# A change to a kernel

A Trainium2 kernel in raw Bass. Each change is traced through the code before it is run; then its result is given, and at the end why.

## The inputs

From the reference program:

~~~python
kernel_name = 'mk_macaron_d1_jaxref_r8_36e828'
_drawn_inputs = setup_inputs
def setup_inputs(seed: int=0):
    np.random.seed(seed)
    _w = jnp.asarray
    def _L0_attn_setup():
        import jax, jax.numpy as jnp
        import numpy as np
        B, N, F, H = (4, 256, 128, 16)
        DH = F // H
        SQRT_D = float(DH) ** 0.5
        key = jax.random.key(seed)
        k1, k2, k3 = jax.random.split(key, 3)
        x = jax.random.normal(k1, (B, N, F), dtype=jnp.float32)
        W_qkv = jax.random.normal(k2, (F, F), dtype=jnp.float32) * (1.0 / np.sqrt(F))
        W_o = jax.random.normal(k3, (F, F), dtype=jnp.float32) * (1.0 / np.sqrt(F))
        return {'x': x, 'W_qkv': W_qkv, 'W_o': W_o}
    _L0_attn_in = _L0_attn_setup()
    def _L0_ffn_setup():
        import jax, jax.numpy as jnp
        import numpy as np
        D, H, E, K = (128, 512, 8, 2)
        B, T = (2, 256)
        def _layernorm(x, g, b, eps=1e-05):
            mu = jnp.mean(x, axis=-1, keepdims=True)
            var = jnp.mean(jnp.square(x - mu), axis=-1, keepdims=True)
            return (x - mu) * jax.lax.rsqrt(var + eps) * g + b
        def _expert(x, g, b, W1, b1, W2, b2, Wo, bo):
            x = _layernorm(x, g, b)
            x1 = x @ W1 + b1
            x2 = jnp.clip(x @ W2 + b2, -20.0, 20.0)
            hidden = jnp.clip(x1 * (x2 * jax.nn.sigmoid(x2)), -10000.0, 10000.0)
            return jnp.clip(hidden @ Wo + bo, -10000.0, 10000.0)
        key = jax.random.key(seed)
        ks = jax.random.split(key, 6)
        s = 0.02
        return {'x': jax.random.normal(ks[0], (B, T, D), jnp.float32), 'ln_g': jnp.ones((D,), jnp.float32), 'ln_b': jnp.zeros((D,), jnp.float32), 'router_w': jax.random.normal(ks[1], (D, E), jnp.float32) * s, 'eg': jnp.ones((E, D), jnp.float32), 'eb': jnp.zeros((E, D), jnp.float32), 'W1': jax.random.normal(ks[2], (E, D, H), jnp.float32) * s, 'b1': jnp.zeros((E, H), jnp.float32), 'W2': jax.random.normal(ks[3], (E, D, H), jnp.float32) * s, 'b2': jnp.zeros((E, H), jnp.float32), 'Wo': jax.random.normal(ks[4], (E, H, D), jnp.float32) * s, 'bo': jnp.zeros((E, D), jnp.float32)}
    _L0_ffn_in = _L0_ffn_setup()
    _d = {'L0_attn_x': _L0_attn_in['x'], 'L0_attn_W_qkv': _L0_attn_in['W_qkv'], 'L0_attn_W_o': _L0_attn_in['W_o'], 'L0_ffn_ln_g': _L0_ffn_in['ln_g'], 'L0_ffn_ln_b': _L0_ffn_in['ln_b'], 'L0_ffn_router_w': _L0_ffn_in['router_w'], 'L0_ffn_eg': _L0_ffn_in['eg'], 'L0_ffn_eb': _L0_ffn_in['eb'], 'L0_ffn_W1': _L0_ffn_in['W1'], 'L0_ffn_b1': _L0_ffn_in['b1'], 'L0_ffn_W2': _L0_ffn_in['W2'], 'L0_ffn_b2': _L0_ffn_in['b2'], 'L0_ffn_Wo': _L0_ffn_in['Wo'], 'L0_ffn_bo': _L0_ffn_in['bo']}
    _x0 = _d['L0_attn_x']
    _d['L0_attn_x'] = jax.random.normal(jax.random.fold_in(jax.random.key(seed), 1), (4, 1024, 128), dtype=_x0.dtype)
    del _x0
    return _d
def setup_inputs(seed=0):
    import zlib
    import numpy as np
    out = dict(_drawn_inputs(seed))
    spreads = {'L0_ffn_ln_g': (1.0, 0.6),
     'L0_ffn_ln_b': (0.0, 0.441),
     'L0_ffn_eg': (1.0, 0.6),
     'L0_ffn_eb': (0.0, 0.8),
     'L0_ffn_b1': (0.0, 0.8),
     'L0_ffn_b2': (0.0, 0.8),
     'L0_ffn_bo': (0.0, 0.1)}
    factors = {'L0_ffn_W1': 6.827, 'L0_ffn_W2': 6.864, 'L0_ffn_Wo': 6.298}
    for name, (base, spread) in spreads.items():
        noise = np.random.default_rng([zlib.crc32(name.encode()), seed]).standard_normal(out[name].shape)
        drawn = base * np.exp(spread * noise) if base else spread * noise
        out[name] = jnp.asarray(drawn.astype(out[name].dtype))
    for name, factor in factors.items():
        out[name] = (out[name] * factor).astype(out[name].dtype)
    return out
~~~

## The kernel

This version passes the check below. Parts that the changes do not touch are left out, as marked.

~~~python
import concourse.bass as bass
from concourse import mybir
from contextlib import ExitStack
F32 = mybir.dt.float32
BF16 = mybir.dt.bfloat16
I32 = mybir.dt.int32
ALU = mybir.AluOpType
ACT = mybir.ActivationFunctionType
AX = mybir.AxisListType
class Tally:
    def __init__(self, sem):
        self.sem, self.value = sem, 0
# ... lines 13 to 19 left out
        self.place, self.emptied, self.last = {}, {}, None
        self.counts = {"act": 0, "dve": 0}
        self.before = {}
    def plan(self, name, emptier):
        assert name not in self.place, name
        self.place[name] = len(self.place) + 1
        self.before[name] = self.last
        self.counts[emptier] += 1
        self.last = self.emptied[name] = (self.by[emptier], self.counts[emptier])
# ... lines 29 to 32 left out
def build_macaron(nc, x, w_qkv, w_o, ln_g, ln_b, router_w, eg, eb, w1, b1, w2, b2, wo, bo, out):
    P = 128
    B, N, F = x.shape
    E, D, H = w1.shape
    HEADS = 16
    DH = F // HEADS
    SCALE = 1.0 / float(DH) ** 0.5
    EPS = 1e-5
    TOPK = 2
    HC = H // P
    BT = N // P
    T = B * BT
    TOKENS = B * N
    X2_LIMIT, LIMIT = 20.0, 10000.0
# ... lines 47 to 59 stand in the diff
    KROWS = MROWS + PARTS
    TEAM = 4
    TEAMS = HEADS // TEAM
    NTEAM = B * TEAMS
    HALF = N // 2
    HT = HALF // P
    OPERANDS = 3
    VS = P // TEAM
    VW = VS // 2
    PROBS = 2 * TEAM
    UNITS = 2 * BT
    UNIT = TEAM
    TURN = UNITS * UNIT
    NSCORES = NTEAM * TURN
    V, G, S, TE, Q = nc.vector, nc.gpsimd, nc.scalar, nc.tensor, nc.sync
    stack = ExitStack()
    with stack:
        def sbuf(name, shape, dt=F32, owner=stack):
            return owner.enter_context(nc.sbuf_tensor(name, shape, dt))
        def semaphore(name):
            return stack.enter_context(nc.semaphore(name))
        x_sb = sbuf("x_sb", [P, T, F])
        record = sbuf("record", [P, E, RECORD])
        ln_g_bc = sbuf("ln_g_bc", [P, F])
        ln_b_bc = sbuf("ln_b_bc", [P, F])
        router_sb = sbuf("router_sb", [P, E])
        identity = sbuf("identity", [P, P])
        before = sbuf("before", [P, P], BF16)
# ... lines 88 to 94 stand in the diff
        tiles_i = sbuf("tiles_i", [1, E], I32)
# ... lines 96 to 107 left out
        class RouteSet:
            def __init__(self, k, owner):
# ... lines 110 to 132 left out
                self.by_dve = semaphore(f"route_dve{k}")
                self.by_pool = semaphore(f"route_pool{k}")
                self.by_act = semaphore(f"route_act{k}")
                self.rows_out = [semaphore(f"rows_out{k}_{j}") for j in range(TOPK)]
        sets = [RouteSet(0, stack)]
        bank = [stack.enter_context(nc.psum_tensor(f"bank{i}", [P, 512], F32)) for i in range(4)]
# ... lines 139 to 150 stand in the diff
        filler = sbuf("filler", [P, BH, ROW], owner=first)
        first.close()
        mixing = ExitStack()
        rec = sbuf("ffn_rec", [P, SLOTS, RECORD], owner=mixing)
        block_rows = sbuf("ffn_block_rows", [P, SLOTS, BH, ROW], owner=mixing)
        block_t = sbuf("ffn_block_t", [P, 2, BLOCK], owner=mixing)
# ... lines 157 to 165 stand in the diff
        rest = xh[:, :, :].rearrange("p t f -> p (t f)")
        xh_t = attn_t = sbuf("att_xh_t", [P, N], owner=minding)
        parts = sbuf("att_parts", [P, PARTS, N], BF16, minding)
        left = sbuf("att_left", [P, OPERANDS, TEAM, N], BF16, minding)
        right = sbuf("att_right", [P, OPERANDS, TEAM, N], BF16, minding)
        values = sbuf("att_values", [P, 2, BT, HEADS, VW], owner=minding)
        neg_max = sbuf("att_neg_max", [P, 2, 2, TEAM, HT], owner=minding)
        max_rest = sbuf("att_max_rest", [TEAM * BT, P], owner=minding)
        max_parts = sbuf("att_max_parts", [TEAM * BT, 2, PARTS, P], BF16, minding)
        probs = sbuf("att_probs", [P, PROBS, HALF], owner=minding)
# ... lines 176 to 185 stand in the diff
        x_in = [semaphore(f"x_in{b}") for b in range(B)]
# ... lines 187 to 193 stand in the diff
        dve_made = semaphore("dve_made")
# ... lines 195 to 197 left out
        fold_act = semaphore("fold_act")
# ... lines 199 to 205 stand in the diff
        combined = semaphore("chunk_combined")
        hidden_ready = semaphore("hidden_ready")
# ... lines 208 to 216 stand in the diff
        blank_dve = semaphore("blank_by_dve")
# ... lines 218 to 229 left out
        exp_done = semaphore("exp_done")
        valued = semaphore("value_products")
        value_copied = semaphore("value_copied")
        out_written = semaphore("out_written")
        route_bank = [SideBank(bank[b], semaphore(f"route_full{b}"), semaphore(f"route_emptied{b}"), None)
                      for b in range(B)]
# ... lines 236 to 241 stand in the diff
        out_rows = out.rearrange("b n f -> (b n) f")
        JOBS = [(0, b, 0, BT, 0) for b in range(B)]
        JOBS += [(1, b, 0, BT, 1 + b) for b in range(B - 1)]
        JOBS += [(1, B - 1, h * HT, HT, B + h) for h in range(2)]
# ... lines 246 to 255 left out
        def by_dve(job, step):
# ... lines 257 to 299 left out
        def plan(slot, *chore):
            chores[slot].append(chore)
# ... lines 302 to 309 left out
        for i in range(NTEAM):
            b, team = divmod(i, TEAMS)
            for half in range(2):
                at = i * TURN + (half + 1) * BT * UNIT + 1
# ... lines 314 to 322 stand in the diff
                for k in range(ROUTE_STEPS):
                    plan(i * TURN + 98 + (0, 4, 7, 29, 31, 33, 37, 41, 59, 62, 66, 70, 80)[k], "route", JOBS[B + b - 1], k)
        for h in range(2):
            at = NTEAM * TURN + 18 if h else (NTEAM - 1) * TURN + BT * UNIT + 1 + 16
# ... lines 327 to 359 left out
        def sync_program():
            Q.dma_start(batch(0), batch_rows(x_rows, 0)).then_inc(x_in[0], 16)
            Q.dma_start(ln_g_bc[:, :], ln_g.unsqueeze(0).to_broadcast([P, F])).then_inc(norm_in, 16)
            Q.dma_start(ln_b_bc[:, :], ln_b.unsqueeze(0).to_broadcast([P, F])).then_inc(norm_in, 16)
            Q.dma_start(router_sb[:, :], router_w).then_inc(norm_in, 16)
            for b in range(1, B):
                Q.dma_start(batch(b), batch_rows(x_rows, b)).then_inc(x_in[b], 16)
            Q.dma_start(vec_rows[0:E, :], eg).then_inc(const_in, 16)
# ... lines 368 to 398 stand in the diff
                if job[0] == k:
                    for lane in set_of(job).rows_out:
                        Q.wait_ge(lane, scattered(job) + 16 * job[3])
            for e in range(E):
                at = Q.value_load(end_i[0:1, e:e + 1], min_val=0, max_val=E * REGION)
                Q.dma_start(rows_dram[k][bass.ds(at, BLOCK), :], filler_dram[:, :]).then_inc(filler_out[k], 16)
# ... lines 405 to 408 left out
            else:
# ... lines 410 to 415 stand in the diff
                if i == 0:
                    Q.wait_ge(filler_out[k], 16 * (E + 1))
                sync_load_rows(k, i)
                if i:
# ... lines 420 to 427 stand in the diff
            expert = Q.value_load(whose_i[0:1, 0, i:i + 1], min_val=0, max_val=E - 1)
            Q.dma_start(rec[:, i % SLOTS, :].unsqueeze(1),
                        record[:, bass.ds(expert, 1), :]).then_inc(block_in[i % SLOTS], 16)
        def sync_load_rows(k, i):
            row = Q.value_load(whose_i[0:1, 1, i:i + 1], min_val=0, max_val=E * REGION)
# ... lines 433 to 444 stand in the diff
                if i + 2 < NTEAM:
                    sync_operands(i + 2)
                for slot in range(i * TURN, (i + 1) * TURN):
# ... lines 448 to 452 left out
        def sync_chore(what, which, step):
            if what == "place" and step == 3:
# ... lines 455 to 464 stand in the diff
                Q.dma_start(q_dram[b, heads], parts[heads, :, :]).then_inc(q_out[h], 16)
# ... lines 466 to 471 left out
        def sync_operands(i):
# ... lines 473 to 478 left out
            else:
                Q.wait_ge(scored, (i - OPERANDS + 1) * TURN)
# ... lines 481 to 505 left out
        def pool_program():
            G.memset(identity[:, :], 0.0).then_inc(pool_made, 1)
            G.wait_ge(pool_made, 1)
            G.affine_select(out=identity[:, :], in_=identity[:, :], compare_op=ALU.not_equal, fill=1.0, base=0,
                            pattern=[[-1, P]], channel_multiplier=1).then_inc(pool_made, 1)
# ... lines 511 to 513 left out
            G.affine_select(out=before[:, :], in_=before[:, :], compare_op=ALU.is_gt, fill=0.0,
                            base=0, pattern=[[1, P]], channel_multiplier=-1)
# ... lines 516 to 527 stand in the diff
            pool_experts(0)
# ... lines 529 to 533 left out
            pool_experts(1)
# ... lines 535 to 540 stand in the diff
            k_ffn, b, t0, nt, _ = job
            r = set_of(job)
            src = x_sb[:, b * BT + t0:b * BT + t0 + nt, :]
            if step in (1, 6):
                G.wait_ge(*by_dve(job, SHIFTED1 if step == 1 else SHIFTED2))
                G.tensor_tensor(r.rstd[:, 0:nt], r.shifted[:, 0:nt], minus_half[:, 0:1].to_broadcast([P, nt]),
                                ALU.pow).then_inc(r.by_pool, 1)
            elif step == 2 and on_pool(job):
# ... lines 549 to 556 left out
                G.tensor_tensor(xf, xf, ln_b_bc[:, :].unsqueeze(1).to_broadcast([P, nt, F]),
                                ALU.add).then_inc(xf_by_pool, 1)
# ... lines 559 to 566 left out
            elif step == 12:
                G.wait_ge(*by_dve(job, PLACED))
                for t in range(nt):
                    for k in range(TOPK):
                        G.indirect_dma_start(rows_dram[k_ffn][:, :],
# ... lines 572 to 588 stand in the diff
            if step == 1:
                G.wait_ge(prep_dve, b + 1)
                G.tensor_tensor(r.rstd[:, 0:BT], r.shifted[:, 0:BT], minus_half[:, 0:1].to_broadcast([P, BT]),
# ... lines 592 to 598 left out
            elif step == 11 and b:
                for h in range(2):
                    G.wait_ge(*att_bank.emptied["prepare", b, 7 + 2 * h])
# ... lines 602 to 631 left out
        def scalar_route(job, step):
# ... lines 633 to 643 left out
            elif step == 10:
                S.wait_ge(*by_dve(job, LED))
# ... lines 646 to 649 left out
        def scalar_turn(k, i):
            n = k * BLOCKS + i
            S.wait_ge(turned, n + 1)
            if i >= 2:
                S.wait_ge(chunked, HC * (n - 1))
            S.copy(block_t[:, n % 2, :], turn_bank[n % 2]).then_inc(turn_copied, 1)
        def scalar_experts(k):
            if k:
                S.wait_ge(*att_bank.emptied["rows", (B - 1, 1), 2])
            else:
                S.wait_ge(fold_dve, 4)
                S.wait_ge(fold_act, 1 + E)
                for job in JOBS[:B]:
                    for lane in set_of(job).rows_out:
# ... lines 664 to 693 stand in the diff
            scalar_blank(0)
# ... lines 695 to 700 left out
            for slot in range(NSCORES):
# ... lines 702 to 705 left out
                S.activation(probs[:, slot % PROBS, :], bank[slot % 2][:, :], ACT.Exp,
                             scale=SCALE).then_inc(exp_done, 1)
# ... lines 708 to 753 left out
        def settle(instruction):
            instruction.then_inc(dve_own.sem, 1)
# ... lines 756 to 765 stand in the diff
                    vector_route(job, step)
            vector_fold()
            vector_lay_out(0)
            vector_experts(0)
# ... lines 770 to 775 stand in the diff
            bias = [record[:, :, at:at + HC] for at in (BIAS1, BIAS2)]
            for k in range(2):
# ... lines 778 to 783 stand in the diff
                            ALU.mult, ALU.add).then_inc(fold_dve, 1)
        def vector_statistics(src, nt, r):
# ... lines 786 to 791 left out
        def vector_route(job, step):
            k_ffn, b, t0, nt, _ = job
            r, side = set_of(job), side_of(job)
            src = x_sb[:, b * BT + t0:b * BT + t0 + nt, :]
            few = slice(0, nt)
            shape = [P, nt, E, E]
            theirs = r.logits[:, few, :].unsqueeze(2).to_broadcast(shape)
            mine = r.logits[:, few, :].unsqueeze(3).to_broadcast(shape)
            if step == 0:
                if k_ffn == 0:
                    V.wait_ge(x_in[b], 16)
# ... lines 803 to 863 left out
            elif step == 11:
# ... lines 865 to 885 left out
                settle(V.reciprocal(r.top[:, 1, few], r.top[:, 0, few]))
                if on_pool(job):
                    V.wait_ge(rows_by_pool, pool_jobs(job))
# ... lines 889 to 897 stand in the diff
            settle(V.tensor_tensor(end_f[:, :], total, region[0:1, :], ALU.add))
            V.tensor_copy(end_i[:, :], end_f[:, :]).then_inc(laid_out, 1)
            settle(V.tensor_scalar(tiles_f[:, :], total, float(BLOCK - 1), None, ALU.add))
# ... lines 901 to 917 left out
            V.tensor_tensor(whose[:, 1, :], whose[:, 1, :], local[:, :], ALU.add)
            settle(V.tensor_scalar(whose[:, 0, :], whose[:, 0, :], float(E - 1), None, ALU.min))
            V.tensor_copy(whose_i[:, :, :], whose[:, :, :]).then_inc(laid_out, 1)
# ... lines 921 to 926 stand in the diff
                V.wait_ge(fold_dve, 4)
                V.wait_ge(filler_made, 16)
                for job in JOBS[:B]:
# ... lines 930 to 980 stand in the diff
                vector_chore(*chore)
# ... lines 982 to 1010 left out
        def vector_chore(what, which, step):
# ... lines 1012 to 1015 left out
            elif what == "finish" and step == 2:
# ... lines 1017 to 1020 left out
                if team == 0 and b:
                    V.wait_ge(*att_bank.full(("rows", (b - 1, half), 0)))
# ... lines 1023 to 1027 left out
            elif what == "rows" and step == 3:
                b, half = which
                rows = batch(b)[:, half * HT:(half + 1) * HT, :]
                V.wait_ge(*att_bank.full(("rows", which, 2)))
                V.tensor_tensor(rows, rows, att_bank.psum[:, :].rearrange("p (t f) -> p t f", f=F),
                                ALU.add).then_inc(att_bank.by["dve"], 1)
            elif what == "prepare":
                vector_prepare(which, step)
        def vector_prepare(b, step):
# ... lines 1037 to 1043 stand in the diff
            elif step == 2 and b == 0:
                V.wait_ge(prep_pool, 1)
# ... lines 1046 to 1049 left out
            elif step == 11 and b == 0:
                for h in range(2):
                    V.wait_ge(*att_bank.emptied["prepare", b, 7 + 2 * h])
# ... lines 1053 to 1129 left out
        def tensor_turn(k, i):
            n = k * BLOCKS + i
            TE.wait_ge(block_in[i % SLOTS], 32 * block_loads(n))
            if i >= 2:
                TE.wait_ge(turn_copied, n - 1)
            for r in range(BH):
                last = TE.transpose(turn_bank[n % 2][:, r * P:(r + 1) * P], block_rows[:, i % SLOTS, r, 0:F],
                                    identity[:, :])
            last.then_inc(turned, 1)
        def tensor_experts(k):
            if k == 0:
                TE.wait_ge(fold_dve, 2)
                for job in JOBS[:B]:
                    TE.wait_ge(*route_bank[job[1]].emptied[job, "tally"])
            else:
                TE.wait_ge(att_bank.by["dve"], att_bank.counts["dve"])
                TE.wait_ge(reduced, MAX_STEPS // 2)
                TE.wait_ge(exp_done, NSCORES)
# ... lines 1148 to 1182 stand in the diff
            TE.transpose(wide[0][:, P:2 * P], o_t[:, 0, P:2 * P], identity[:, :]).then_inc(w_att_turned, 1)
# ... lines 1184 to 1332 left out
~~~

## The check

Each version is built for the chip and then run in the instruction-level simulator with its race detector on. The run must end, and the outputs must be finite and agree with the reference within bounds. A version can fail by a data race, a semaphore race, a deadlock, NaN or inf, wrong values, a read of memory that it has not written, or a refusal by the build. The simulator fills memory that was never written with NaN and refuses most reads of bytes that still belong to an earlier tile. The race detector takes semaphore waits and drains, with what follows from them, as order. Queue order serves between TensorE's matmuls and transposes, except in the row-tile case below; on another engine it does not order a compute instruction's write after an earlier compute instruction's read, whatever the distance. It also counts as data races, when nothing orders them, two engines on one PSUM bank and 32-partition quadrant, reads included; two matmuls from different row tiles of one tiling mode into one bank and quadrant; and two Pool instructions in which different Q7 cores both read or both write the same 16 partitions, the cores being counted from each operand's start partition. A wait on an engine's compute instruction covers its earlier compute instructions. Most reads of SBUF or PSUM bytes last written under another tensor's name are refused, padding included.

## Change 1, to the kernel above

~~~diff
--- before.py
+++ after.py
@@ -47,13 +47,15 @@
     W1, W2, WO = 0, H, 2 * H
     BIAS1, BIAS2, CLIP_LO, CLIP_HI = (3 * H + k * HC for k in range(4))
     BO = 3 * H + 4 * HC
-    RECORD = BO + F
-    GATE, NUMBER, ROW = F, F + 1, F + 2
+    RECORD = BO + 1
+    GATE, GOES, ROW = F, F + 1, F + 2
     BLOCK = 2 * P
     BH = BLOCK // P
     REGION = TOKENS + BLOCK
     BLOCKS = (TOPK * TOKENS - E) // BLOCK + E
     SLOTS = 6
+    YSETS = 3
+    RESULTS = TOPK * TOKENS
     PARTS = 3
     ROWS = DH * PARTS * PARTS
     MROWS = -(-ROWS // 32) * 32
@@ -88,7 +90,7 @@
         ones = sbuf("ones", [P, P], BF16)
         earlier = sbuf("earlier", [P, E, E])
         minus_half = sbuf("minus_half", [P, 1])
-        number = sbuf("number", [P, T])
+        goes = sbuf("goes", [P, T, TOPK], I32)
         region = sbuf("region", [P, E])
         block_f = sbuf("block_f", [1, BLOCKS])
         unit = sbuf("unit", [1, E])
@@ -139,12 +141,12 @@
         wide = [stack.enter_context(nc.psum_tensor(f"wide{i}", [P, 1024], F32)) for i in range(2)]
         first = ExitStack()
         sets.extend(RouteSet(k, first) for k in range(1, B))
-        VEC = 2 * E + 2 * E * HC
+        VEC = 2 * E + 2 * E * HC + E
         vec_rows = sbuf("vec_rows", [VEC, P], owner=first)
         vecs = sbuf("vecs", [P, VEC], owner=first)
         eg_col, eb_col = vecs[:, 0:E], vecs[:, E:2 * E]
-        b_col = [vecs[:, 2 * E:2 * E + E * HC], vecs[:, 2 * E + E * HC:VEC]]
-        numbering = sbuf("numbering", [P, T], I32, first)
+        b_col = [vecs[:, 2 * E + k * E * HC:2 * E + (k + 1) * E * HC] for k in range(2)]
+        bo_col = vecs[:, VEC - E:VEC]
         regions = sbuf("regions", [P, E], I32, first)
         blocks_i = sbuf("blocks_i", [1, BLOCKS], I32, first)
         spares_i = sbuf("spares_i", [P, BH], I32, first)
@@ -157,9 +159,13 @@
         x2c = sbuf("ffn_x2c", [P, 2, BLOCK], owner=mixing)
         silu = sbuf("ffn_silu", [P, 2, BLOCK], owner=mixing)
         hidden = sbuf("ffn_hidden", [P, 2, HC, BLOCK], owner=mixing)
-        y = sbuf("ffn_y", [P, 2, BH, F], owner=mixing)
-        number_i = sbuf("ffn_number_i", [P, 2, BH], I32, mixing)
+        y_t = sbuf("ffn_y_t", [P, 2, BLOCK], owner=mixing)
+        y = sbuf("ffn_y", [P, YSETS, BH, F], owner=mixing)
         mixing.close()
+        ending = ExitStack()
+        CHUNKS, CT = 2 * B, T // (2 * B)
+        last_y = sbuf("last_y", [P, CHUNKS, CT, TOPK, F], owner=ending)
+        ending.close()
         minding = ExitStack()
         xh = sbuf("att_xh", [P, BT, F], owner=minding)
         q_t = sbuf("att_q_t", [P, N], owner=minding)
@@ -176,10 +182,11 @@
         o_t = sbuf("att_o_t", [P, 2, HALF], owner=minding)
         inv_sum = sbuf("att_inv_sum", [P, HT, TEAM], owner=minding)
         attn = sbuf("att_attn", [P, BT, F], owner=minding)
+        mixed = [sbuf("att_mixed", [P, BT, F], owner=minding), xh]
         minding.close()
         rows_dram = [nc.dram_tensor(f"rows{k}_dram", [E * REGION + BLOCK, ROW], F32) for k in range(2)]
         filler_dram = nc.dram_tensor("filler_dram", [BLOCK, ROW], F32)
-        sum_dram = [nc.dram_tensor(f"sum{k}_dram", [TOKENS + BLOCK, F], F32) for k in range(2)]
+        y_dram = [nc.dram_tensor(f"y{k}_dram", [RESULTS + BLOCK, F], F32) for k in range(2)]
         q_dram = nc.dram_tensor("q_parts_dram", [B, P, PARTS, N], BF16)
         q_copies_dram = nc.dram_tensor("q_copies_dram", [B, PARTS, P, PARTS, N], BF16)
         max_dram = nc.dram_tensor("max_parts_dram", [NTEAM, 2, PARTS, TEAM, HALF], BF16)
@@ -187,7 +194,6 @@
         norm_in = semaphore("norm_and_router_in")
         const_in = semaphore("const_in")
         expert_in = [semaphore(f"expert_in{e}") for e in range(E)]
-        x_in_sum = [semaphore(f"x_into_sum{k}") for k in range(2)]
         filler_made = semaphore("filler_made")
         filler_out = [semaphore(f"filler_out{k}") for k in range(2)]
         pool_made = semaphore("pool_made")
@@ -199,7 +205,7 @@
         fold_dve = semaphore("fold_dve")
         laid_out = semaphore("laid_out")
         block_in = [semaphore(f"block_in{s}") for s in range(SLOTS)]
-        added_at = [semaphore(f"added{r}") for r in range(BH)]
+        scattered_y = [semaphore(f"y_scattered{r}") for r in range(YSETS)]
         chunked = semaphore("chunk_products")
         clipped = semaphore("chunk_clipped")
         silu_done = semaphore("silu_done")
@@ -208,9 +214,14 @@
         turned = semaphore("block_turned")
         turn_copied = semaphore("block_turn_copied")
         product = semaphore("second_product")
-        summed = semaphore("y_from_psum")
+        biased = semaphore("y_biased")
         y_clipped = semaphore("y_clipped")
+        turned_back = semaphore("y_turned_back")
         weighed = semaphore("y_weighed")
+        last_in = [semaphore(f"last_y_in{k}") for k in range(8)]
+        last_added = semaphore("last_added")
+        mixed_in = semaphore("mixed_in")
+        mixed_added = semaphore("mixed_added")
         w_att_in = semaphore("attention_weights_in")
         w_att_turned = semaphore("attention_weights_turned")
         w_att_copied = semaphore("attention_weights_copied")
@@ -236,6 +247,11 @@
         att_bank = SideBank(bank[2], semaphore("side_full"), semaphore("side_by_act"), semaphore("side_by_dve"))
         def batch_rows(tensor, b):
             return tensor[b * N:(b + 1) * N, :].rearrange("(p t) f -> p t f", p=P)
+        def results(k, b):
+            rows = y_dram[k][b * TOPK * N:(b + 1) * TOPK * N, :]
+            return rows.rearrange("(p t k) f -> p t k f", p=P, k=TOPK)
+        def y_scatters(n, r):
+            return 16 * BH * len(range(r, n, YSETS))
         def batch(b):
             return x_sb[:, b * BT:(b + 1) * BT, :]
         x_rows = x.rearrange("b n f -> (b n) f")
@@ -314,9 +330,10 @@
                 for k, wait in enumerate((1, 5, 7)):
                     plan(at + wait, "finish", (i, half), k)
                 if team == TEAMS - 1:
-                    for k, wait in enumerate((9, 10, 13, 15, 17)[:5 if half else 4]):
+                    for k, wait in enumerate((9, 10, 13, 15)):
                         plan(at + wait, "rows", (b, half), k)
             if team == 0 and b + 1 < B:
+                plan(i * TURN + 2, "mix", b + 1, 0)
                 for k, wait in enumerate((21, 23, 26, 46, 48, 50, 52, 54, 56, 58, 60, 62, 88, 90, 92, 94, 96)):
                     plan(i * TURN + wait, "prepare", b + 1, k)
             if team == 0 and b:
@@ -368,31 +385,36 @@
             Q.dma_start(vec_rows[E:2 * E, :], eb).then_inc(const_in, 16)
             Q.dma_start(vec_rows[2 * E:2 * E + E * HC, :],
                         b1.rearrange("e (c p) -> (e c) p", p=P)).then_inc(const_in, 16)
-            Q.dma_start(vec_rows[2 * E + E * HC:VEC, :],
+            Q.dma_start(vec_rows[2 * E + E * HC:2 * E + 2 * E * HC, :],
                         b2.rearrange("e (c p) -> (e c) p", p=P)).then_inc(const_in, 16)
-            Q.dma_start(record[:, :, BO:BO + F], bo.unsqueeze(0).to_broadcast([P, E, F])).then_inc(const_in, 16)
+            Q.dma_start(vec_rows[VEC - E:VEC, :], bo).then_inc(const_in, 16)
             for e in range(E):
                 Q.dma_start(record[:, e, W1:W1 + H], w1[e]).then_inc(expert_in[e], 16)
                 Q.dma_start(record[:, e, W2:W2 + H], w2[e]).then_inc(expert_in[e], 16)
                 Q.dma_start(record[:, e, WO:WO + H].rearrange("p (c d) -> p c d", d=F),
                             wo[e].rearrange("(c p) d -> p c d", p=P)).then_inc(expert_in[e], 16)
-            Q.dma_start(sum_dram[0][0:TOKENS, :], x_rows).then_inc(x_in_sum[0], 16)
-            Q.wait_ge(dve_made, 1)
+            Q.wait_ge(pool_made, 4)
             Q.dma_start(filler_dram[:, :].rearrange("(p r) c -> p r c", r=BH), filler[:, :, :]).then_inc(filler_made, 16)
             Q.wait_ge(filler_made, 16)
             for k in range(2):
                 Q.dma_start(rows_dram[k][E * REGION:E * REGION + BLOCK, :], filler_dram[:, :]).then_inc(filler_out[k], 16)
             sync_experts(0)
-            for r in range(BH):
-                Q.wait_ge(added_at[r], 16 * BLOCKS)
-            for b in range(B):
-                Q.dma_start(batch(b), batch_rows(sum_dram[0], b)).then_inc(x_in[b], 16)
+            sync_results_written(0)
             sync_attention()
             sync_experts(1)
-            for r in range(BH):
-                Q.wait_ge(added_at[r], 32 * BLOCKS)
-            Q.dma_start(out_rows, sum_dram[1][0:TOKENS, :]).then_inc(out_written, 16)
-            Q.wait_ge(out_written, 16)
+            sync_results_written(1)
+            for n in range(CHUNKS):
+                b, h = divmod(n, 2)
+                Q.dma_start(last_y[:, n, :, :, :], results(1, b)[:, h * CT:(h + 1) * CT, :, :]).then_inc(last_in[n], 16)
+            for n in range(CHUNKS):
+                b, h = divmod(n, 2)
+                Q.wait_ge(last_added, 2 * n + 2)
+                Q.dma_start(batch_rows(out_rows, b)[:, h * CT:(h + 1) * CT, :],
+                            batch(b)[:, h * CT:(h + 1) * CT, :]).then_inc(out_written, 16)
+            Q.wait_ge(out_written, 16 * CHUNKS)
+        def sync_results_written(k):
+            for r in range(YSETS):
+                Q.wait_ge(scattered_y[r], y_scatters((k + 1) * BLOCKS, r))
         def sync_experts(k):
             Q.wait_ge(laid_out, 2 * k + 1)
             for job in JOBS:
@@ -410,6 +432,7 @@
                 Q.wait_ge(valued, NTEAM * UNITS)
                 Q.wait_ge(*att_bank.emptied["rows", (B - 1, 1), 2])
                 Q.wait_ge(value_copied, 2 * NTEAM)
+                Q.wait_ge(mixed_added, 2 * B)
             for i in range(SLOTS):
                 if i == 0:
                     sync_load_record(k, i)
@@ -420,8 +443,7 @@
                     sync_load_record(k, i)
             for i in range(BLOCKS - SLOTS):
                 n = k * BLOCKS + i
-                Q.wait_ge(weighed, n + 1)
-                Q.wait_ge(product, n + 1)
+                Q.wait_ge(scattered_y[n % YSETS], y_scatters(n + 1, n % YSETS))
                 sync_load_rows(k, i + SLOTS)
                 sync_load_record(k, i + SLOTS)
         def sync_load_record(k, i):
@@ -433,12 +455,12 @@
             Q.dma_start(block_rows[:, i % SLOTS, :, :], rows_dram[k][bass.ds(row, BLOCK), :]
                         .rearrange("(p r) c -> p r c", r=BH)).then_inc(block_in[i % SLOTS], 16)
         def sync_attention():
-            Q.wait_ge(combined, HC * BLOCKS)
-            Q.wait_ge(summed, BLOCKS)
+            sync_mixed(0)
             Q.dma_start(o_t[:, 0, 0:P], w_qkv).then_inc(w_att_in, 16)
             Q.dma_start(o_t[:, 0, P:2 * P], w_o).then_inc(w_att_in, 16)
             sync_prepare(0, 12)
             sync_operands(1)
+            sync_mixed(1)
             for chore in first_chores:
                 sync_chore(*chore)
             for i in range(NTEAM):
@@ -455,10 +477,13 @@
                 sync_place(which)
             elif what == "prepare" and step == 12:
                 sync_prepare(which, step)
-            elif what == "rows" and step == 4:
-                b = which[0]
-                Q.wait_ge(*att_bank.emptied["rows", which, 2])
-                Q.dma_start(batch_rows(sum_dram[1], b), batch(b)).then_inc(x_in_sum[1], 16)
+                if which + 1 < B:
+                    sync_mixed(which + 1)
+        def sync_mixed(b):
+            if b:
+                Q.wait_ge(mixed_added, 2 * b)
+            for k in range(TOPK):
+                Q.dma_start(mixed[k][:, :, :], results(0, b)[:, :, k, :]).then_inc(mixed_in, 16)
         def sync_prepare(b, step):
             Q.wait_ge(split_done, b + 1)
             for h, heads in enumerate((slice(0, TEAM * DH), slice(TEAM * DH, P))):
@@ -516,12 +541,14 @@
             pool_settle(G.memset(earlier[:, :, :], 1.0))
             G.affine_select(out=earlier[:, :, :], in_=earlier[:, :, :], compare_op=ALU.is_gt,
                             fill=0.0, base=0, pattern=[[1, E], [-1, E]], channel_multiplier=0)
-            G.iota(numbering[:, :], pattern=[[N, B], [1, BT]], base=0, channel_multiplier=BT)
+            G.iota(goes[:, :, :], pattern=[[TOPK * N, B], [1, BT * TOPK]], base=0, channel_multiplier=BT * TOPK)
             G.iota(regions[:, :], pattern=[[REGION, E]], base=0, channel_multiplier=0)
             G.iota(blocks_i[:, :], pattern=[[1, BLOCKS]], base=0, channel_multiplier=0)
-            G.iota(spares_i[:, :], pattern=[[1, BH]], base=TOKENS, channel_multiplier=BH)
+            G.iota(spares_i[:, :], pattern=[[1, BH]], base=RESULTS, channel_multiplier=BH)
             G.memset(unit[:, :], 1.0)
             G.memset(filler[:, :, :], 0.0).then_inc(pool_made, 1)
+            G.wait_ge(pool_made, 3)
+            G.tensor_copy(filler[:, :, GOES].bitcast(I32), spares_i[:, :]).then_inc(pool_made, 1)
             for job, step in skewed():
                 if job:
                     pool_route(job, step)
@@ -535,6 +562,11 @@
         def pool_chore(what, which, step):
             if what == "prepare":
                 pool_prepare(which, step)
+            elif what == "mix":
+                G.wait_ge(mixed_in, 16 * TOPK * (which + 1))
+                for k in range(TOPK):
+                    G.wait_ge(mixed_added, 2 * which + k)
+                    G.tensor_tensor(batch(which), batch(which), mixed[k][:, :, :], ALU.add).then_inc(mixed_added, 1)
             elif what == "route":
                 pool_route(which, step)
         def pool_route(job, step):
@@ -572,17 +604,15 @@
                                              bass.IndirectOffsetOnAxis(ap=r.place_i[:, k, t:t + 1], axis=0),
                                              r.rows[:, t, k, :], None).then_inc(r.rows_out[k], 16)
         def pool_experts(k):
-            G.wait_ge(x_in_sum[k], 16 if k == 0 else 16 * B)
             for i in range(BLOCKS):
                 n = k * BLOCKS + i
                 G.wait_ge(weighed, n + 1)
-                if n:
-                    G.wait_ge(added_at[0], 16 * n)
-                    G.wait_ge(added_at[1], 16 * n)
                 for r in range(BH):
-                    G.indirect_dma_start(sum_dram[k][:, :],
-                                         bass.IndirectOffsetOnAxis(ap=number_i[:, n % 2, r:r + 1], axis=0),
-                                         y[:, n % 2, r, :], None, compute_op=ALU.add).then_inc(added_at[r], 16)
+                    G.indirect_dma_start(y_dram[k][:, :],
+                                         bass.IndirectOffsetOnAxis(
+                                             ap=block_rows[:, i % SLOTS, r, GOES:GOES + 1].bitcast(I32), axis=0),
+                                         y[:, n % YSETS, r, :], None, bounds_check=RESULTS - 1,
+                                         oob_is_err=False).then_inc(scattered_y[n % YSETS], 16)
         def pool_prepare(b, step):
             r = sets[0]
             src = batch(b)
@@ -664,30 +694,47 @@
                         S.wait_ge(lane, 16 * BT)
             scalar_turn(k, 0)
             for i in range(BLOCKS):
-                m = k * BLOCKS + i
-                for c in range(HC):
-                    n = m * HC + c
-                    S.wait_ge(clipped, n + 1)
-                    if n >= 2:
-                        S.wait_ge(combined, n - 1)
-                    S.activation(silu[:, n % 2, :], x2c[:, n % 2, :], ACT.Silu,
-                                 bias=rec[:, i % SLOTS, BIAS2 + c:BIAS2 + c + 1]).then_inc(silu_done, 1)
-                    if c == 0 and i + 1 < BLOCKS:
-                        scalar_turn(k, i + 1)
-                    if c == HC - 1 and i:
-                        scalar_weigh(k, i - 1)
+                scalar_silu(k, i, 0)
+                if i + 1 < BLOCKS:
+                    scalar_turn(k, i + 1)
+                if i >= 2:
+                    scalar_weigh(k, i - 2)
+                scalar_silu(k, i, 1)
+                scalar_silu(k, i, 2)
+                if i:
+                    scalar_bias(k, i - 1)
+                scalar_silu(k, i, 3)
+            scalar_weigh(k, BLOCKS - 2)
+            scalar_bias(k, BLOCKS - 1)
             scalar_weigh(k, BLOCKS - 1)
+        def scalar_silu(k, i, c):
+            n = (k * BLOCKS + i) * HC + c
+            S.wait_ge(clipped, n + 1)
+            if n >= 2:
+                S.wait_ge(combined, n - 1)
+            S.activation(silu[:, n % 2, :], x2c[:, n % 2, :], ACT.Silu,
+                         bias=rec[:, i % SLOTS, BIAS2 + c:BIAS2 + c + 1]).then_inc(silu_done, 1)
+        def scalar_bias(k, i):
+            n, s = k * BLOCKS + i, i % SLOTS
+            S.wait_ge(product, n + 1)
+            if n >= 2:
+                S.wait_ge(turned_back, n - 1)
+            S.activation(y_t[:, n % 2, :], y_bank[n % 2], ACT.Identity,
+                         bias=rec[:, s, BO:BO + 1]).then_inc(biased, 1)
         def scalar_weigh(k, i):
             n, s = k * BLOCKS + i, i % SLOTS
-            S.wait_ge(y_clipped, n + 1)
-            S.activation(y[:, n % 2, 0, :], y[:, n % 2, 0, :], ACT.Copy, scale=block_rows[:, s, 0, GATE:GATE + 1])
-            S.activation(y[:, n % 2, 1, :], y[:, n % 2, 1, :], ACT.Copy,
-                         scale=block_rows[:, s, 1, GATE:GATE + 1]).then_inc(weighed, 1)
+            S.wait_ge(turned_back, n + 1)
+            if n >= YSETS:
+                S.wait_ge(scattered_y[n % YSETS], y_scatters(n, n % YSETS))
+            for r in range(BH):
+                last = S.activation(y[:, n % YSETS, r, :], back_bank[n % 2][:, r * P:(r + 1) * P], ACT.Copy,
+                                    scale=block_rows[:, s, r, GATE:GATE + 1])
+            last.then_inc(weighed, 1)
         def scalar_attention():
             S.wait_ge(combined, HC * BLOCKS)
             S.wait_ge(product, BLOCKS)
-            for r in range(BH):
-                S.wait_ge(added_at[r], 16 * BLOCKS)
+            for r in range(YSETS):
+                S.wait_ge(scattered_y[r], y_scatters(BLOCKS, r))
             S.wait_ge(w_att_turned, 1)
             S.copy(wqkv_t[:, :], wide[0][:, 0:P])
             S.copy(wo_t[:, :], wide[0][:, P:2 * P]).then_inc(w_att_copied, 1)
@@ -756,10 +803,8 @@
             V.wait_ge(dve_own.sem, dve_own.up())
         def vector_program():
             V.wait_ge(pool_made, 3)
-            V.tensor_copy(number[:, :], numbering[:, :])
             V.tensor_copy(region[:, :], regions[:, :])
-            V.tensor_copy(block_f[:, :], blocks_i[:, :])
-            V.tensor_copy(filler[:, :, NUMBER], spares_i[:, :]).then_inc(dve_made, 1)
+            V.tensor_copy(block_f[:, :], blocks_i[:, :]).then_inc(dve_made, 1)
             V.wait_ge(dve_made, 1)
             for job, step in skewed():
                 if job:
@@ -770,6 +815,7 @@
             vector_attention()
             vector_lay_out(1)
             vector_experts(1)
+            vector_last_sums()
         def vector_fold():
             V.wait_ge(fold_act, 1)
             V.wait_ge(fold_pe, 1 + E)
@@ -778,6 +824,7 @@
                 V.tensor_tensor(bias[k], wide[1][:, k * 512:k * 512 + E * HC].rearrange("p (e c) -> p e c", c=HC),
                                 b_col[k].rearrange("p (e c) -> p e c", c=HC), ALU.add).then_inc(fold_dve, 1)
             V.wait_ge(fold_dve, 2)
+            V.tensor_copy(record[:, :, BO], bo_col)
             V.tensor_scalar(record[:, :, CLIP_LO:CLIP_LO + HC], bias[1], -1.0, -X2_LIMIT,
                             ALU.mult, ALU.add).then_inc(fold_dve, 1)
             V.tensor_scalar(record[:, :, CLIP_HI:CLIP_HI + HC], bias[1], -1.0, X2_LIMIT,
@@ -889,9 +936,8 @@
                 V.tensor_scalar(r.rows[:, few, 0, GATE], r.top[:, 1, few], 0.5, None, ALU.mult)
                 V.scalar_tensor_tensor(r.rows[:, few, 1, GATE], r.top[:, 1, few], 0.5, r.ratio[:, few],
                                        ALU.mult, ALU.mult)
-                V.tensor_copy(r.rows[:, few, :, NUMBER],
-                              number[:, b * BT + t0:b * BT + t0 + nt].unsqueeze(2).to_broadcast([P, nt, TOPK])
-                              ).then_inc(r.by_dve, 1)
+                V.tensor_copy(r.rows[:, few, :, GOES].bitcast(I32),
+                              goes[:, b * BT + t0:b * BT + t0 + nt, :]).then_inc(r.by_dve, 1)
         def vector_lay_out(k):
             ended = [j for j in JOBS if j[0] == k][-1]
             total = set_of(ended).counts[0:1, ended[3], :]
@@ -921,6 +967,7 @@
         chunk_bank = [bank[0], bank[1], bank[2], wide[0][:, 0:512]]
         y_bank = [bank[3][:, 0:BLOCK], wide[1][:, 0:BLOCK]]
         turn_bank = [wide[0][:, 512:512 + BLOCK], wide[1][:, 512:512 + BLOCK]]
+        back_bank = [bank[3][:, BLOCK:2 * BLOCK], wide[1][:, BLOCK:2 * BLOCK]]
         def vector_experts(k):
             if k == 0:
                 V.wait_ge(fold_act, 1 + E)
@@ -930,51 +977,61 @@
                     for lane in set_of(job).rows_out:
                         V.wait_ge(lane, 16 * BT)
             for i in range(BLOCKS):
-                m = k * BLOCKS + i
-                s = i % SLOTS
-                for c in range(HC):
-                    n = m * HC + c
-                    V.wait_ge(chunked, n + 1)
-                    if n >= 2:
-                        V.wait_ge(silu_done, n - 1)
-                    V.tensor_scalar(x2c[:, n % 2, :], chunk_bank[n % 4][:, 0:BLOCK],
-                                    rec[:, s, CLIP_LO + c:CLIP_LO + c + 1], rec[:, s, CLIP_HI + c:CLIP_HI + c + 1],
-                                    ALU.max, ALU.min).then_inc(clipped, 1)
-                    if (i, c) != (0, 0):
-                        vector_combine(n - 1, (i if c else i - 1) % SLOTS)
-                    if c == HC - 1 and i:
-                        vector_add_block(k, i - 1)
-            vector_combine((k + 1) * BLOCKS * HC - 1, (BLOCKS - 1) % SLOTS)
-            vector_add_block(k, BLOCKS - 1)
-        def vector_combine(n, s):
-            m, c = divmod(n, HC)
+                vector_clip(k, i, 0)
+                if i:
+                    vector_combine(k, i - 1, 3)
+                    vector_clip_hidden(k, i - 1)
+                vector_clip(k, i, 1)
+                vector_combine(k, i, 0)
+                vector_clip(k, i, 2)
+                vector_combine(k, i, 1)
+                vector_combine(k, i, 2)
+                if i:
+                    vector_clip_y(k, i - 1)
+                vector_clip(k, i, 3)
+            vector_combine(k, BLOCKS - 1, 3)
+            vector_clip_hidden(k, BLOCKS - 1)
+            vector_clip_y(k, BLOCKS - 1)
+        def vector_clip(k, i, c):
+            n, s = (k * BLOCKS + i) * HC + c, i % SLOTS
+            V.wait_ge(chunked, n + 1)
+            if n >= 2:
+                V.wait_ge(silu_done, n - 1)
+            V.tensor_scalar(x2c[:, n % 2, :], chunk_bank[n % 4][:, 0:BLOCK],
+                            rec[:, s, CLIP_LO + c:CLIP_LO + c + 1], rec[:, s, CLIP_HI + c:CLIP_HI + c + 1],
+                            ALU.max, ALU.min).then_inc(clipped, 1)
+        def vector_combine(k, i, c):
+            m, s = k * BLOCKS + i, i % SLOTS
+            n = m * HC + c
             V.wait_ge(silu_done, n + 1)
             if c == 0 and m >= 2:
                 V.wait_ge(product, m - 1)
             V.scalar_tensor_tensor(hidden[:, m % 2, c, :], chunk_bank[n % 4][:, BLOCK:2 * BLOCK],
                                    rec[:, s, BIAS1 + c:BIAS1 + c + 1], silu[:, n % 2, :],
                                    ALU.add, ALU.mult).then_inc(combined, 1)
-            if c == HC - 1:
-                V.wait_ge(combined, n + 1)
-                V.tensor_scalar(hidden[:, m % 2, :, :], hidden[:, m % 2, :, :], LIMIT, -LIMIT,
-                                ALU.min, ALU.max).then_inc(hidden_ready, 1)
-        def vector_add_block(k, i):
-            n, s = k * BLOCKS + i, i % SLOTS
-            mine = y[:, n % 2, :, :]
-            V.wait_ge(product, n + 1)
-            if n >= 2:
-                V.wait_ge(added_at[0], 16 * (n - 1))
-                V.wait_ge(added_at[1], 16 * (n - 1))
-            V.tensor_tensor(mine, y_bank[n % 2].rearrange("p (r f) -> p r f", f=F),
-                            rec[:, s, BO:BO + F].unsqueeze(1).to_broadcast([P, BH, F]), ALU.add).then_inc(summed, 1)
-            V.wait_ge(summed, n + 1)
-            V.tensor_scalar(mine, mine, LIMIT, -LIMIT, ALU.min, ALU.max)
-            V.tensor_copy(number_i[:, n % 2, :], block_rows[:, s, :, NUMBER]).then_inc(y_clipped, 1)
+        def vector_clip_hidden(k, i):
+            m = k * BLOCKS + i
+            V.wait_ge(combined, HC * (m + 1))
+            V.tensor_scalar(hidden[:, m % 2, :, :], hidden[:, m % 2, :, :], LIMIT, -LIMIT,
+                            ALU.min, ALU.max).then_inc(hidden_ready, 1)
+        def vector_clip_y(k, i):
+            n = k * BLOCKS + i
+            V.wait_ge(biased, n + 1)
+            V.tensor_scalar(y_t[:, n % 2, :], y_t[:, n % 2, :], LIMIT, -LIMIT,
+                            ALU.min, ALU.max).then_inc(y_clipped, 1)
+        def vector_last_sums():
+            for n in range(CHUNKS):
+                b, h = divmod(n, 2)
+                rows = batch(b)[:, h * CT:(h + 1) * CT, :]
+                V.wait_ge(last_in[n], 16)
+                for k in range(TOPK):
+                    V.tensor_tensor(rows, rows, last_y[:, n, :, k, :], ALU.add).then_inc(last_added, 1)
+                    V.wait_ge(last_added, 2 * n + k + 1)
         def vector_attention():
             V.wait_ge(product, BLOCKS)
             V.wait_ge(weighed, BLOCKS)
-            for r in range(BH):
-                V.wait_ge(added_at[r], 16 * BLOCKS)
+            for r in range(YSETS):
+                V.wait_ge(scattered_y[r], y_scatters(BLOCKS, r))
             vector_blank(0)
             V.memset(bank[3][:, :], 0.0).then_inc(blank_dve, 1)
             for chore in PREPARED:
@@ -1037,7 +1094,12 @@
             r = sets[0]
             src = batch(b)
             if step == 0:
-                V.wait_ge(x_in[b], 32)
+                if b == 0:
+                    V.wait_ge(mixed_in, 16 * TOPK)
+                    for k in range(TOPK):
+                        V.tensor_tensor(src, src, mixed[k][:, :, :], ALU.add).then_inc(mixed_added, 1)
+                        V.wait_ge(mixed_added, k + 1)
+                V.wait_ge(mixed_added, 2 * b + 2)
                 vector_statistics(src, BT, r)
                 V.tensor_scalar(r.shifted[:, :], r.mean_var[:, :, 1], 1.0, EPS,
                                 ALU.mult, ALU.add).then_inc(prep_dve, 1)
@@ -1148,35 +1210,51 @@
                 TE.wait_ge(att_bank.by["act"], att_bank.counts["act"])
             tensor_turn(k, 0)
             for i in range(BLOCKS):
-                m, s = k * BLOCKS + i, i % SLOTS
-                TE.wait_ge(turn_copied, m + 1)
-                for c in range(HC):
-                    n = m * HC + c
-                    both = chunk_bank[n % 4]
-                    if n >= 4:
-                        TE.wait_ge(combined, n - 3)
-                    TE.matmul(both[:, 0:BLOCK], rec[:, s, W2 + c * P:W2 + (c + 1) * P], block_t[:, m % 2, :],
-                              start=True, stop=True)
-                    TE.matmul(both[:, BLOCK:2 * BLOCK], rec[:, s, W1 + c * P:W1 + (c + 1) * P], block_t[:, m % 2, :],
-                              start=True, stop=True).then_inc(chunked, 1)
-                    if c == 0 and i + 1 < BLOCKS:
-                        tensor_turn(k, i + 1)
-                    if c == HC - 1 and i:
-                        tensor_second(k, i - 1)
+                TE.wait_ge(turn_copied, k * BLOCKS + i + 1)
+                tensor_chunk(k, i, 0)
+                if i >= 2:
+                    tensor_turn_back(k, i - 2)
+                if i + 1 < BLOCKS:
+                    tensor_turn(k, i + 1)
+                tensor_chunk(k, i, 1)
+                tensor_chunk(k, i, 2)
+                if i:
+                    tensor_second(k, i - 1)
+                tensor_chunk(k, i, 3)
+            tensor_turn_back(k, BLOCKS - 2)
             tensor_second(k, BLOCKS - 1)
+            tensor_turn_back(k, BLOCKS - 1)
+        def tensor_chunk(k, i, c):
+            m, s = k * BLOCKS + i, i % SLOTS
+            n = m * HC + c
+            both = chunk_bank[n % 4]
+            if n >= 4:
+                TE.wait_ge(combined, n - 3)
+            TE.matmul(both[:, 0:BLOCK], rec[:, s, W2 + c * P:W2 + (c + 1) * P], block_t[:, m % 2, :],
+                      start=True, stop=True)
+            TE.matmul(both[:, BLOCK:2 * BLOCK], rec[:, s, W1 + c * P:W1 + (c + 1) * P], block_t[:, m % 2, :],
+                      start=True, stop=True).then_inc(chunked, 1)
         def tensor_second(k, i):
             n, s = k * BLOCKS + i, i % SLOTS
             TE.wait_ge(hidden_ready, n + 1)
             if n >= 2:
-                TE.wait_ge(summed, n - 1)
+                TE.wait_ge(biased, n - 1)
+            for c in range(HC):
+                last = TE.matmul(y_bank[n % 2], rec[:, s, WO + c * F:WO + (c + 1) * F], hidden[:, n % 2, c, :],
+                                 start=(c == 0), stop=(c == HC - 1))
+            last.then_inc(product, 1)
+        def tensor_turn_back(k, i):
+            n = k * BLOCKS + i
+            TE.wait_ge(y_clipped, n + 1)
+            if n >= 2:
+                TE.wait_ge(weighed, n - 1)
             for r in range(BH):
-                for c in range(HC):
-                    last = TE.matmul(y_bank[n % 2][:, r * F:(r + 1) * F], hidden[:, n % 2, c, r * P:(r + 1) * P],
-                                     rec[:, s, WO + c * F:WO + (c + 1) * F], start=(c == 0), stop=(c == HC - 1))
-            last.then_inc(product, 1)
+                last = TE.transpose(back_bank[n % 2][:, r * P:(r + 1) * P], y_t[:, n % 2, r * P:(r + 1) * P],
+                                    identity[:, :])
+            last.then_inc(turned_back, 1)
         def tensor_attention():
             TE.wait_ge(w_att_in, 32)
-            TE.wait_ge(summed, BLOCKS)
+            TE.wait_ge(weighed, BLOCKS)
             TE.wait_ge(combined, HC * BLOCKS)
             TE.wait_ge(turn_copied, BLOCKS)
             TE.transpose(wide[0][:, 0:P], o_t[:, 0, 0:P], identity[:, :])
~~~

### Trace

1. Hunks in order.
   - Constants: `RECORD = BO + 1`; `GOES` replaces `NUMBER`; `YSETS = 3`, `RESULTS` = 8192.
   - `goes` [P,32,2] int32 replaces `number`.
   - `VEC` grows by E, with `bo_col`; `numbering` goes.
   - `y_t`, three-set `y`, `last_y`, `mixed` (the second entry is `xh`), `y_dram`.
   - Semaphores `scattered_y`, `biased`, `turned_back`, `last_in`, `last_added`, `mixed_in`, `mixed_added` come; `added_at`, `summed`, `x_in_sum` go.
   - Plan: "rows" step 4 goes, "mix" comes.
   - Sync, Pool, Scalar, Vector and Tensor programs are rewritten to match, with `back_bank` in the upper halves of `bank[3]` and `wide[1]`'s first bank.

2. Constants and bias column. VEC = 16 + 64 + 8 = 88 rows, within 128 partitions. `const_in` still gets five DMAs. `vec_rows[VEC - E:VEC, :]` takes bo [8,128], so `bo_col` is [F, E]. `V.tensor_copy(record[:, :, BO], bo_col)` stands after `V.wait_ge(fold_act, 1)`, as `b_col`'s read does, and before the third `fold_dve` increment, so a wait for 4 covers it. The transposing lines are left out; `vecs` is sized by VEC.

3. Do destination indices match result rows? The iota gives 2048b + 16p + (2t+k). `results` views batch b as "(p t k)", row 2048b + 16p + 2t + k. Equal, and every row 0..8191 is named once. All values stay below 2^24, so even a copy through fp32 would be exact. DVE reads `goes` after `pool_made` 3, whose memset follows the iota.

4. Filler. Pool waits for 3, copies `spares_i` (8192..8447) over the memset column, and increments to 4; Sync waits for 4. `bounds_check=RESULTS - 1` with `oob_is_err=False` drops these rows, so repeated filler indices do not meet in DRAM. The index bits sit in an fp32 column as tiny denormals and only DMAs move them; the turn reads `0:F`.

5. Scatter semaphores. BLOCKS = 31 + 8 = 39. Block n adds 32 to `scattered_y[n % 3]`. Can block n+3's increments satisfy a wait meant for block n? For n = 0, block 3's scatter needs `weighed` 4, and `scalar_weigh` for 3 first waits `y_scatters(3, 0)` = 32, block 0's full count. So no. The same line guards `y`'s reuse. Sync waits `y_scatters(n + 1, ...)` before refilling slot `i % SLOTS`, covering the offsets and gates in `block_rows`, and through `weighed` every `rec` reader of that block.

6. Expert loop, middle trip i.
   - PE: chunk 0, back(i-2), turn(i+1), chunks 1 and 2, second(i-1), chunk 3.
   - DVE: clip 0, combine(i-1,3), clip_hidden(i-1), clip 1, combine 0, clip 2, combines 1 and 2, clip_y(i-1), clip 3.
   - Act: silu 0, turn(i+1), weigh(i-2), silu 1 and 2, bias(i-1), silu 3.
   
   Does anything wait in a circle? Second(i-1) needs hidden_ready(i-1), issued after combine(i-1,3), which waits for silu(i-1,3) from the previous trip and stands behind clip 0, whose chunk 0 PE issues before second(i-1). Bias(i-1) then needs that product; clip_y needs bias; clip 3 needs chunk 3, free after combine(i-1,3). Silu 3 needs combine(i,1), before clip_y. Back(i-2) needs clip_y from trip i-1. First trips skip back and weigh below i = 2. The tail runs back(37), second(38), back(38) against weigh(37), bias(38), weigh(38), with DVE's last three calls feeding them. It drains.

7. PSUM sharing. `y_bank[n % 2]` and `back_bank[n % 2]` share one bank, and the Trainium skill's PSUM page makes any two engines on one bank and quadrant a collision. Back(n) follows bias(n) through `y_clipped`. Second(n+2) waits only `biased` n+1; is weigh(n) behind it? It also waits hidden_ready(n+2), hence combine(n+2,3), hence silu(n+2,3), which Act issues after weigh(n) in trip n+2. Attached completions cover earlier Act instructions, so the read is over. At the tail, weigh(36) precedes silu(38,1), so second(38) is safe too. Matmul groups are contiguous on PE; a transpose clearing written-bits finds the group closed and already read.

8. Buffers. `y_t` set n % 2 is rewritten by bias(n) after `turned_back` n-1, back(n-2). DVE's in-place clips wait `biased` and the full `combined` count. Hidden's reuse keeps `product` m-1. The second product [F, tokens] uses WO [128,128] as stationary and 256 columns; the bias is per partition F, and the turn back restores [token, F] for a per-token gate. Shapes and halves agree.

9. Attention entry. Sync waits for all scatters of layer 0, then loads `mixed[0]` and `xh`. DVE adds both for batch 0, waiting `mixed_added` 1 and 2, before `xh` is overwritten as a normalised tile. For b = 1, `sync_mixed(1)` waits `mixed_added` 2 and follows `split_done` 1; overwriting `xh` and its view `rest` then is safe if the split is their last use. Those readers are partly left out; printed values lead through `xh_t` and `parts`.

10. Pool "mix" for batch 1 at slot 2 waits `mixed_in` 64, then `mixed_added` 2 and 3, leaving 4. DVE's step 0 waits 4, and Pool's step 1 waits `prep_dve`, so later `xh` writes follow the reads. Batch 2's load is issued after batch 1's step 12, planned at slot 88, long before its mix at slot 4·TURN + 2. Batch 3 repeats this, ending at 8, which Sync awaits before layer 1 refills the overlays. Dispatchers partly left out could mishandle "mix"; printed ones branch by name.

11. Overlays and space. Mixing tensors: rec 37272 bytes, block_rows to 43520, y_t from 57856, y to 62976. In the attention layout those last bytes lie in `right` (43008 to 67584), whose PE readers finish before Act's last exp. `last_y` is 32768 bytes over `rec`; Sync loads it after every layer-1 scatter, which follows every reader. The attention peak changes by +4096 for `att_mixed`, +128 for `goes` and -4064 for `record`: 160 bytes, small, and the total cannot be formed.

12. Ending. CHUNKS = 8, CT = 4. Chunk 0 waits `last_in[0]` 16 and adds k = 0 and 1 with waits 1 and 2; Sync stores at 2. Chunk 7 ends at 16, and `out_written` reaches 128. Each in-place add has its semaphore wait, and `last_y` is written in full under its own name.

13. Weighing. No failure is met on the printed lines. The remaining doubts are unseen uses of `xh` after the split, unseen dispatch of "mix", and the build's handling of bounds-dropped rows. The riskiest new access is second(n+2) writing the bank that weigh(n) reads, closed by `TE.wait_ge(hidden_ready, n + 1)` together with Act's placing of `scalar_weigh(k, i - 2)` before `scalar_silu(k, i, 1)`. The forecast is a pass.

Verdict before the run: it passes the check (chance of passing: 82 in 100).

### Result

The version passed the check. It also gave the right result on a Trainium2 chip.

## Why change 1 passed

A near version failed with a data race:

~~~text
RaceCondition: Single-core race (core 0)
WRITE(y0_dram) without proper synchronization with prior op WRITE(y0_dram) that updates y_scattered2 to 368, but this WRITE only waited on y_scattered2 >= 352. Both are SDMA packets (numbered per (queue, engine) ring, over the whole run, in the order their producers registered them): prior is packet #134 on SWDGE queue 0 (qPoolDynamic) engine 3; current is packet #136 on SWDGE queue 0 (qPoolDynamic) engine 0: different SDMA engines of one queue, and nothing but a waited semaphore orders packets across engines. Remedy: wait the earlier DMA's semaphore before issuing the later one, or keep every [cut]
[cut]
~~~

From that version to this one:

~~~diff
--- before.py
+++ after.py
@@ -612,5 +612,6 @@
                                          bass.IndirectOffsetOnAxis(
                                              ap=block_rows[:, i % SLOTS, r, GOES:GOES + 1].bitcast(I32), axis=0),
-                                         y[:, n % YSETS, r, :], None).then_inc(scattered_y[n % YSETS], 16)
+                                         y[:, n % YSETS, r, :], None, bounds_check=RESULTS - 1,
+                                         oob_is_err=False).then_inc(scattered_y[n % YSETS], 16)
         def pool_prepare(b, step):
             r = sets[0]
~~~

The easiest place to break is the scatter in `pool_experts`. The change drops the `added_at` waits that put each block's DMAs after the previous block's. It then lets blocks run ahead over `YSETS` semaphores.

Real rows are safe because `goes` names each of rows 0 to 8191 once. Filler rows are not: `spares_i` holds 8192 to 8447, and every partly filled or empty block repeats those indices.

The deciding rule comes from the DMA skill page and the message alike: nothing orders DMAs across engines except a waited semaphore. `bounds_check=RESULTS - 1` with `oob_is_err=False` drops every index above 8191, so no two scatters write the same row.

The near version lacks only those arguments. Its message fits: 352 = 11 × 32 is what `scalar_weigh` of block 35 waits, `y_scatters(35, 2)`, and 368 is that block's first scatter. The message does not name the second scatter. It is likely one of block 36 or 37, which know `y_scattered2` no further than that same wait. Block 35's own second scatter is unlikely, because filler indices within one block differ.

`y` itself is kept by the same wait in `scalar_weigh`, and the shared PSUM bank by `hidden_ready` with the placing of `scalar_weigh(k, i - 2)`.

The trace in hindsight. The forecast was right. Step 4 decided it: "drops these rows, so repeated filler indices do not meet in DRAM", with step 3 showing that real rows are unique. Step 5 closed the reuse of `y` and of its semaphore.



Step 13 ranked the shared PSUM bank as riskiest and left the dropped rows as a doubt. The near run shows that the scatter was the place where two arguments decided the case. The pass settles that doubt, and also those about `xh` after the split and the dispatch of "mix". Steps 9 and 10 rested there on left-out lines, and step 2 on unseen transposes.

To carry over. When scatters that used to wait for each other are allowed to overlap, list every destination row, padding included, and check that rows named by two blocks are either dropped by the bounds check or ordered by a wait on a completion semaphore or an explicit drain on Pool.
